# A change to a kernel

A Trainium2 kernel in raw Bass. Each change is traced through the code before it is run; then its result is given, and at the end why.

## The inputs

From the reference program:

~~~python
kernel_name = 'mk_adj_preln_d2_adj_r2_637f2f'
~~~

The reference program's inputs, by name, type and shape:

~~~text
x: float32 [32, 256, 128]
adj: float32 [32, 256, 256]
L0_gnn_weight: float32 [128, 128]
L0_gnn_bias: float32 [128]
L1_gnn_w_se: float32 [3, 128]
L1_gnn_b_se: float32 [3]
L1_gnn_conv1_w: float32 [128, 128, 1]
L1_gnn_bn1_g: float32 [128]
L1_gnn_bn1_b: float32 [128]
L1_gnn_bn1_m: float32 [128]
L1_gnn_bn1_v: float32 [128]
L1_gnn_conv2_w: float32 [128, 128, 17]
L1_gnn_bn2_g: float32 [128]
L1_gnn_bn2_b: float32 [128]
L1_gnn_bn2_m: float32 [128]
L1_gnn_bn2_v: float32 [128]
L1_gnn_w_msg: float32 [128, 128]
L1_gnn_b_msg: float32 [128]
L1_gnn_w_ih: float32 [384, 256]
L1_gnn_b_ih: float32 [384]
L1_gnn_w_hh: float32 [384, 128]
L1_gnn_b_hh: float32 [384]
~~~

## The kernel

This version passes the check below. Parts that the changes do not touch are left out, as marked.

~~~python
from contextlib import ExitStack
import concourse.bass as bass
from concourse import mybir
P = 128
TAPS = 17
HALF = (TAPS + 1) // 2
LN_EPS = 1e-5
BN_EPS = 1e-5
F32 = mybir.dt.float32
F32R = mybir.dt.float32r
ACT = mybir.ActivationFunctionType
ALU = mybir.AluOpType
BN1_G, BN1_B, BN1_M, BN1_V, BN2_G, BN2_B, BN2_M, BN2_V, IH_R, IH_Z, IH_N, HH_R, HH_Z, HH_N = range(14)
ROW_BIAS0, ROW_BMSG = range(2)
A0, A1, AT = 5, 5, 4
S0, S1 = 5, 4
OWN_CONV, OWN_TS, SHARED_CONV = 3 * 2 * (A0 + A1), 3 * 2 * AT, 3 * (2 * AT + S0 + S1 + AT)
def build_program(nc, x, adj, w0_in, w1_in, w2_in, wms_in, wih_in, whh_in, cols_in, rows_in, bse_in, y):
    B, N, D = x.shape
    assert D == P and N == 2 * P and B % 4 == 0
    PAIRS = B // 2
    TILES = 2 * N // P
    NT = N // P
    COLS = 2 * N
    FEATS = bse_in.shape[0]
    MS = P + FEATS
    LAG = 2
    LAST = PAIRS - 1
    W1 = 0
    WHH = W1 + P
    WIH = WHH + 3 * P
    W2 = WIH + 6 * P
    OWN = W2
    OWN_T = OWN + 2 * (A0 + A1) * P
    SUM = OWN_T + 2 * AT * P
    SUM_T = SUM + (S0 + S1) * P
    WEND = SUM_T + AT * P
    QPH = N // 4
    ROW = QPH + 4
    C1PAD = 4
    C1ROW = N + 12
    SROW = QPH + 2
    K_ONE = 3 * FEATS
    K_SQ = K_ONE + 2
    K_RIGHT = 32
    with ExitStack() as ctx:
        def sb(name, shape, dt=F32):
            return ctx.enter_context(nc.sbuf_tensor(name, shape, dt))
        def sem(name):
            return ctx.enter_context(nc.semaphore(name))
        psum = ctx.enter_context(nc.psum_tensor("psum", [P, 8, COLS], F32))
# ... lines 52 to 54 left out
        ps_own_t, ps_nmp = bank[2], bank[2]
# ... lines 56 to 65 left out
        def part_of(stretch, k, count=1):
            return stretch[:, k * COLS:(k + count) * COLS]
# ... lines 68 to 84 left out
        X = [sb(f"X{q}", [P, TILES, P]) for q in range(2)]
        ADJ = [sb(f"ADJ{q}", [P, 2, NT, N]) for q in range(2)]
# ... lines 87 to 103 left out
        RES = [sb(f"RES{d}", [P, TILES, P]) for d in range(3)]
# ... lines 105 to 111 left out
        sums = sb("sums", [P, 5, 2, SROW])
        sums_hi = sb("sums_hi", [P, 5, 4, ROW], F32R)
        sums_lo = sb("sums_lo", [P, 5, 4, ROW], F32R)
        shared_t = part_of(stretch_b, 0)[:, 0:N]
        own = part_of(stretch_b, 2, 2).rearrange("p (f r c) -> p f r c", f=2, r=2)
        shared = part_of(stretch_b, 4).rearrange("p (r c) -> p r c", r=2)
        feats = sb("feats", [P, TILES, FEATS])
        feats_sq = sb("feats_sq", [P, TILES, FEATS])
        norm_sq = sb("norm_sq", [P, TILES])
        k_node = sb("k_node", [P, TILES, 2 * K_RIGHT], F32R)
        kL = sb("kL", [P, COLS], F32R)
        kR = sb("kR", [P, COLS], F32R)
        msg_hi = sb("msg_hi", [P, TILES, P], F32R)
        msg_lo = sb("msg_lo", [P, TILES, P], F32R)
        edges_hi = sb("edges_hi", [P, 2, NT, N], F32R)
        edges_lo = sb("edges_lo", [P, 2, NT, N], F32R)
        cr = part_of(stretch_b, 1)
        xc_hi = sb("xc_hi", [P, COLS], F32R)
        xc_lo = sb("xc_lo", [P, COLS], F32R)
        nmp_hi = [sb(f"nmp_hi{q}", [P, COLS], F32R) for q in range(2)]
        nmp_lo = [sb(f"nmp_lo{q}", [P, COLS], F32R) for q in range(2)]
        msg_b = h0
        kern = sb("kern", [P, 2, NT, N])
        edges = kern
        uT = xn1[:].rearrange("p t d -> p (t d)")
        uT_early = kern[:, 0].rearrange("p m n -> p (m n)")
        half_ghn, tanh_r, tanh_z, n_gate, h_minus_n, yT = (part_of(stretch_a, 1 + k) for k in range(6))
        rg, n_in, z_part = half_ghn, half_ghn, h_minus_n
        OUT = [part_of(stretch_a, 7 + q).rearrange("p (t d) -> p t d", t=TILES) for q in range(2)]
# ... lines 141 to 145 left out
        x_loaded = [sem(f"x_loaded{q}") for q in range(2)]
        adj_loaded = [[sem(f"adj_loaded{q}_{b}") for b in range(2)] for q in range(2)]
        y_stored = [sem(f"y_stored{q}") for q in range(2)]
        adjT_done, u_done, out_done, hT_done = sem("adjT_done"), sem("u_done"), sem("out_done"), sem("hT_done")
        own_done, own_t_done, shared_t_done, conv_done = sem("own_done"), sem("own_t_done"), sem("shared_t_done"), sem("conv_done")
        c1_done, msg_done, kT_done = sem("c1_done"), sem("msg_done"), sem("kT_done")
        kernel_done, nmp_done, ghn_done = sem("kernel_done"), sem("nmp_done"), sem("ghn_done")
        r_done, z_done, gin_done, yT_done = sem("r_done"), sem("z_done"), sem("gin_done"), sem("yT_done")
        nmp_used = sem("nmp_used")
        adjT_copied, h0_ready, uT_ready = sem("adjT_copied"), sem("h0_ready"), sem("uT_ready")
        hT_hi_ready, hT_ready, c1_hi_ready, c1_ready = sem("hT_hi_ready"), sem("hT_ready"), sem("c1_hi_ready"), sem("c1_ready")
        sums_hi_ready, shared_t_ready = sem("sums_hi_ready"), sem("shared_t_ready")
        kL_ready, kern_ready, msg_hi_ready, edges_hi_ready = sem("kL_ready"), sem("kern_ready"), sem("msg_hi_ready"), sem("edges_hi_ready")
        xc_hi_ready, nmp_hi_ready, half_ghn_ready = sem("xc_hi_ready"), sem("nmp_hi_ready"), sem("half_ghn_ready")
        tanh_r_ready, tanh_z_ready, n_ready = sem("tanh_r_ready"), sem("tanh_z_ready"), sem("n_ready")
        stats0_ready = sem("stats0_ready")
        x1_ready = sem("x1_ready")
        stats1_ready, xn1_ready = sem("stats1_ready"), sem("xn1_ready")
        k_node_ready, kR_ready, msg_b_ready, msg_lo_ready = sem("k_node_ready"), sem("kR_ready"), sem("msg_b_ready"), sem("msg_lo_ready")
        edges_ready, sums_lo_ready = sem("edges_ready"), sem("sums_lo_ready")
        own_added, own_t_added, shared_ready = sem("own_added"), sem("own_t_added"), sem("shared_ready")
        cr_ready, xc_lo_ready, nmp_lo_ready = sem("cr_ready"), sem("xc_lo_ready"), sem("nmp_lo_ready")
        rg_ready, n_in_ready, z_part_ready, yT_ready, out_ready = sem("rg_ready"), sem("n_in_ready"), sem("z_part_ready"), sem("yT_ready"), sem("out_ready")
        deg_ready, roots0_ready, scale0_ready, xb_ready = sem("deg_ready"), sem("roots0_ready"), sem("scale0_ready"), sem("xb_ready")
        rstd1_ready, hT_lo_ready, c1_lo_ready = sem("rstd1_ready"), sem("hT_lo_ready"), sem("c1_lo_ready")
        pair_sums_ready, sums_ready = sem("pair_sums_ready"), sem("sums_ready")
        edges_lo_ready, hn_ready = sem("edges_lo_ready"), sem("hn_ready")
        def loads_of(n, q):
            return 8 * (n - q) + 16
        x_pairs = x.rearrange("(n b) (t p) d -> n p (b t) d", b=2, p=P)
        y_pairs = y.rearrange("(n b) (t p) d -> n p (b t) d", b=2, p=P)
        adj_pairs = adj.rearrange("(n b) (t p) m -> n p b t m", b=2, p=P)
        def sweep(eng, step):
            for h in range(4):
                step(h, h % 4)
            steady = (PAIRS - 2 - 4) // 4 * 4
            with eng.Fori(4, 1 + steady, 4) as i:
                for d in range(4):
                    step(i + d, d)
            for h in range(4 + steady, PAIRS + LAG):
                step(h, h % 4)
        def exists(n):
            return not isinstance(n, int) or 0 <= n < PAIRS
        def is_first(n):
            return isinstance(n, int) and n == 0
        def is_last(n):
            return isinstance(n, int) and n == LAST
        def phases(t):
            return t.rearrange("p (n f) -> p f n", f=4)
# ... lines 195 to 197 left out
            def load(n, q):
                for b in range(2):
                    sp.dma_start(ADJ[q][:, b], adj_pairs[n, :, b]).then_inc(adj_loaded[q][b], 16)
                sp.dma_start(X[q][:], x_pairs[n]).then_inc(x_loaded[q], 16)
# ... lines 202 to 213 left out
            def step(h, d):
                if exists(h + 2):
                    sp.wait_ge(adjT_done, 2 * (h + 1))
                    sp.wait_ge(h0_ready, h + 1)
                    sp.wait_ge(xb_ready, h + 1)
                    load(h + 2, d % 2)
                if exists(h - 3):
                    q = (d + 1) % 2
                    sp.wait_ge(out_ready, h - 2)
                    sp.dma_start(y_pairs[h - 3], OUT[q][:]).then_inc(y_stored[q], 16)
# ... lines 224 to 231 left out
        def _(pe):
            def w(part, at, width=P):
                return part[:, at:at + width]
            def product(out, left, right, first, last):
                (lh, ll), (rh, rl) = left, right
                pe.matmul(out, lh, rh, start=first, stop=False)
                pe.matmul(out, ll, rh, start=False, stop=False)
                return pe.matmul(out, lh, rl, start=False, stop=last)
            def weight(at, width=P):
                return w(w_hi, at, width), w(w_lo, at, width)
            def transpose_adj(n, q):
                for b in range(2):
                    pe.wait_ge(adj_loaded[q][b], loads_of(n, q))
                    pe_bank = ps_adjT[b].rearrange("p (m n) -> p m n", m=NT)
                    for mt in range(NT):
                        for nt in range(NT):
                            last = pe.transpose(pe_bank[:, mt, nt * P:(nt + 1) * P],
                                                ADJ[q][:, b, nt, mt * P:(mt + 1) * P], ident[:])
                    last.then_inc(adjT_done, 1)
            def aggregate(n, q, out=ps_u):
                pe.wait_ge(h0_ready, n + 1)
                pe.wait_ge(adjT_copied, TILES * (n + 1))
                for b in range(2):
                    for mt in range(NT):
                        last = pe.matmul(out[:, b * N:(b + 1) * N], h0[:, b * NT + mt, :], adjT[q][:, b, mt, :],
                                         start=mt == 0, stop=mt == NT - 1)
                last.then_inc(u_done, 1)
            def project(n, out=ps_out, rows_of=uT):
                pe.wait_ge(uT_ready, n + 1)
                for t in range(TILES):
                    c = slice(t * P, (t + 1) * P)
                    last = pe.matmul(out[:, c], rows_of[:, c], w0[:], start=True, stop=True)
                last.then_inc(out_done, 1)
            def transpose_h(n):
                pe.wait_ge(xn1_ready, n + 1)
                for t in range(TILES):
                    last = pe.transpose(ps_hT[:, t * P:(t + 1) * P], xn1[:, t, :], ident[:])
                last.then_inc(hT_done, 1)
            def transpose_y(n):
                pe.wait_ge(yT_ready, n + 1)
                for t in range(TILES):
                    last = pe.transpose(ps_yT[:, t * P:(t + 1) * P], yT[:, t * P:(t + 1) * P], ident[:])
                last.then_inc(yT_done, 1)
            def first_conv(n, d):
                pe.wait_ge(hT_hi_ready, n + 1)
                pe.wait_ge(hT_lo_ready, n + 1)
                product(ps_c1, weight(W1), (hT_hi[:, d], hT_lo[:, d]), True, True).then_inc(c1_done, 1)
            def message_inputs(n, d):
                pe.wait_ge(hT_ready, n + 1)
                for t in range(TILES):
                    last = pe.matmul(ps_ms_tiles[:, t // 2, t % 2, :], hT[:, d, t * P:(t + 1) * P], wms[:],
                                     start=True, stop=True)
                last.then_inc(msg_done, 1)
# ... lines 285 to 339 left out
            def transpose_k(n):
                pe.wait_ge(k_node_ready, 7 * (n + 1))
                for b in range(2):
                    last = pe.transpose(ps_kT[:, b * P:(b + 1) * P], k_node[:, b * NT:(b + 1) * NT, :].bitcast(F32), ident[:])
                last.then_inc(kT_done, 1)
            def distances(n):
                pe.wait_ge(kL_ready, NT * (n + 1))
                pe.wait_ge(kR_ready, NT * (n + 1))
                for b in range(2):
                    for mt in range(NT):
                        c = b * N + mt * P
                        last = pe.matmul(ps_kernel[b][:, mt * N:(mt + 1) * N], kL[:, c:c + P], kR[:, b * N:(b + 1) * N],
                                         start=True, stop=True)
                    last.then_inc(kernel_done, 1)
            def messages(n):
                pe.wait_ge(edges_hi_ready, 2 * (n + 1))
                pe.wait_ge(edges_lo_ready, 2 * (n + 1))
                pe.wait_ge(msg_lo_ready, n + 1)
                for b in range(2):
                    for mt in range(NT):
                        t = b * NT + mt
                        last = product(ps_nmp[:, b * N:(b + 1) * N], (msg_hi[:, t, :], msg_lo[:, t, :]),
                                       (edges_hi[:, b, mt, :], edges_lo[:, b, mt, :]), mt == 0, mt == NT - 1)
                last.then_inc(nmp_done, 1)
            def keep_busy(count):
                for _ in range(count):
                    pe.matmul(ps_c1[:, 0:P], ident[:], ident[:], start=True, stop=True)
            pe.wait_ge(ident_ready, 1)
            keep_busy(6)
            transpose_adj(0, 0)
            keep_busy(6)
            pe.wait_ge(adjT_copied, TILES)
            transpose_adj(1, 1)
            aggregate(0, 0)
            pe.wait_ge(weights_in[0], 32)
# ... lines 375 to 383 left out
            def step(h, d):
# ... lines 385 to 389 left out
                def conv(a, b):
                    if q == 1 and exists(h):
                        own_conv(h, a, min(b, OWN_CONV))
                    if q == 0 and exists(n):
                        shared_conv(h, a, min(b, SHARED_CONV))
# ... lines 395 to 424 left out
                if exists(h):
                    pe.wait_ge(msg_b_ready, h + 1)
                    distances(h)
                conv(20, 38)
                if exists(h + 2):
                    pe.wait_ge(kern_ready, 2 * (h + 1))
                    transpose_adj(h + 2, q)
                conv(38, SHARED_CONV)
                if exists(n):
                    if exists(h + 1):
                        pe.wait_ge(x1_ready, h + 2)
                    if is_first(n):
                        pe.wait_ge(gates_lo, 1)
                    product(ps_ghn, weight(WHH + g), hp, True, True).then_inc(ghn_done, 1)
                    if exists(h - 3):
                        pe.wait_ge(out_ready, h - 2)
# ... lines 441 to 451 left out
                if exists(n):
                    if exists(h + 1):
                        pe.wait_ge(hT_ready, h + 2)
                    product(ps_z, weight(WHH + z), hp, True, False)
                    product(ps_z, weight(WIH + 3 * P + z), mp, False, False).then_inc(nmp_used, 1)
                    pe.wait_ge(xc_hi_ready, n + 1)
                    pe.wait_ge(xc_lo_ready, n + 1)
                    product(ps_r, weight(WIH + r), cp, False, True).then_inc(r_done, 1)
                    product(ps_gin, weight(WIH + g), cp, False, True).then_inc(gin_done, 1)
                    product(ps_z, weight(WIH + z), cp, False, True).then_inc(z_done, 1)
            sweep(pe, step)
            for b in range(2):
# ... lines 464 to 469 left out
        def _(act):
# ... lines 471 to 473 left out
            def copy_adj(n, q):
                for b in range(2):
                    act.wait_ge(adjT_done, 2 * n + b + 1)
                    if b == 0:
                        act.wait_ge(roots0_ready, 2 * n)
                    for mt in range(NT):
                        t = b * NT + mt
                        act.activation(adjT[q][:, b, mt, :], ps_adjT[b][:, mt * N:(mt + 1) * N], ACT.Copy,
                                       accum_out=powers0[:, 1, t:t + 1]).then_inc(adjT_copied, 1)
            def relu_h0(n, q):
                act.wait_ge(scale0_ready, 2 * (n + 1))
                for t in range(TILES):
                    last = act.activation(h0[:, t, :], X[q][:, t, :], ACT.Relu, scale=scale0[:, t:t + 1],
                                          bias=shift0[:, t:t + 1])
                last.then_inc(h0_ready, 1)
            def copy_u(n, source=ps_u, out=uT):
                act.wait_ge(u_done, n + 1)
                act.activation(out, source, ACT.Copy).then_inc(uT_ready, 1)
            def relu_h(n, d):
                act.wait_ge(hT_done, n + 1)
                act.activation(hT_hi[:, d], ps_hT, ACT.Relu).then_inc(hT_hi_ready, 1)
                act.activation(hT[:, d], ps_hT, ACT.Relu).then_inc(hT_ready, 1)
            def update_gate(n):
                act.wait_ge(z_done, n + 1)
                act.activation(tanh_z[:], ps_z, ACT.Tanh, bias=gate_bias[:, 1:2],
                               scale=0.5).then_inc(tanh_z_ready, 1)
            def new_state(n):
                act.wait_ge(n_in_ready, n + 1)
                act.activation(n_gate[:], n_in[:], ACT.Tanh, bias=cols[:, IH_N:IH_N + 1]).then_inc(n_ready, 1)
            def split_sums(n, q):
                act.wait_ge(sums_ready, n + 1)
                act.activation(sums_hi[:, :, 2 * q:2 * q + 2, 1:SROW], sums[:, :, :, 0:SROW - 1],
                               ACT.Copy).then_inc(sums_hi_ready, 1)
            def split_xc(n):
                act.wait_ge(cr_ready, n + 1)
                act.activation(xc_hi[:], cr, ACT.Relu).then_inc(xc_hi_ready, 1)
            copy_adj(0, 0)
            relu_h0(0, 0)
            copy_adj(1, 1)
            copy_u(0, ps_u, uT_early)
            act.wait_ge(weights_in[1], 64)
            act.activation(w_hi[:, W1:W2], w_f[:, W1:W2], ACT.Copy).then_inc(plain_hi, 1)
            relu_h0(1, 1)
            act.wait_ge(out_done, 1)
            copy_u(1, ps_u1, uT_early)
            for half in range(2):
                act.wait_ge(own_z_ready, half + 1)
                at = OWN + half * (A0 + A1) * P
                act.activation(w_hi[:, at:at + 2 * A0 * P].rearrange("p (f k o) -> p f k o", f=2, k=A0), own_z[:, half],
                               ACT.Copy).then_inc(own_hi, 1)
                if half == 0:
                    relu_h(0, 0)
            act.wait_ge(vectors_ready, 4)
            act.wait_ge(consts_ready, 14)
            def step(h, d):
# ... lines 529 to 533 left out
                if exists(h):
                    act.wait_ge(c1_done, h + 1)
                    bn1 = dict(scale=bn_scale[:, 0:1], bias=bn_shift[:, 0:1])
                    act.activation(c1_hi[:, :, 2 * q:2 * q + 2, 2:2 + QPH], ps_c1.rearrange("p (b j f) -> p f b j", b=2, f=4),
                                   ACT.Relu, **bn1).then_inc(c1_hi_ready, 1)
                    act.activation(c1[:, :, C1PAD:C1PAD + N], ps_c1.rearrange("p (b n) -> p b n", b=2), ACT.Relu,
                                   **bn1).then_inc(c1_ready, 1)
                if is_first(h):
                    relu_h(h + 1, d + 1)
                elif exists(h + 1):
                    copy_u(h + 1)
                if exists(h):
                    act.wait_ge(kT_done, h + 1)
                    kT = ps_kT[:, 0:2 * P].rearrange("p (b n) -> p b n", b=2)
                    for side, (part, part_ready) in enumerate(((kL, kL_ready), (kR, kR_ready))):
                        for mt in range(NT):
                            at = (2 * mt + side) * K_RIGHT
                            act.activation(part[0:K_RIGHT, :].rearrange("p (b t n) -> p t b n", b=2, t=NT)[:, mt],
                                           kT[at:at + K_RIGHT], ACT.Copy).then_inc(part_ready, 1)
                    act.wait_ge(msg_b_ready, h + 1)
                    act.activation(msg_hi[:], msg_b[:],
                                   ACT.Relu).then_inc(msg_hi_ready, 1)
                if q == 1 and exists(n):
                    split_xc(n)
                if exists(h):
                    for b in range(2):
                        act.wait_ge(kernel_done, 2 * h + b + 1)
                        act.activation(kern[:, b], ps_kernel[b].rearrange("p (m n) -> p m n", m=NT),
                                       ACT.Exp, scale=2.0).then_inc(kern_ready, 1)
                    for b in range(2):
                        act.wait_ge(edges_ready, 2 * h + b + 1)
                        act.activation(edges_hi[:, b], edges[:, b], ACT.Copy).then_inc(edges_hi_ready, 1)
                if exists(h + 2):
                    copy_adj(h + 2, q)
                if is_first(h):
                    act.activation(w_hi[:, OWN_T:SUM].rearrange("p (f k o) -> p f k o", f=2, k=AT), own_f[:, :, 2:2 + 2 * AT:2, :],
                                   ACT.Copy).then_inc(rest_hi, 1)
                    act.activation(w_hi[:, SUM_T:WEND].rearrange("p (k o) -> p k o", k=AT), taps[:, 4:1 + 4 * AT:4, :],
                                   ACT.Copy).then_inc(rest_hi, 1)
                    act.wait_ge(sum_z_ready, 2)
                    act.activation(w_hi[:, SUM:SUM_T].rearrange("p (k o) -> p k o", k=S0 + S1), sum_z[:],
                                   ACT.Copy).then_inc(rest_hi, 1)
                if q == 1 and exists(h):
                    split_sums(h, q)
                if q == 0 and exists(n):
                    act.wait_ge(shared_t_done, h)
# ... lines 580 to 591 left out
                if exists(h):
                    act.wait_ge(nmp_done, h + 1)
                    if exists(n):
                        act.wait_ge(nmp_used, n + 1)
                    act.activation(nmp_hi[q][:], ps_nmp, ACT.Copy).then_inc(nmp_hi_ready, 1)
                if q == 0 and exists(h):
                    if exists(n):
# ... lines 599 to 608 left out
        def _(dve):
            def measure(source, stats, stats_sem):
                for t in range(TILES):
                    dve.bn_stats(stats[:, t, :], source[:, t, :]).then_inc(stats_sem, 1)
            def combine(n, stats, parts, mean, sign, power, stats_sem):
                even, odd = stats[:, :, 0:3], stats[:, :, 3:6]
                dve.wait_ge(stats_sem, 10 * n + 4)
                dve.tensor_tensor(parts[:, :, 0:2], even[:, :, 1:3], odd[:, :, 1:3], ALU.add).then_inc(stats_sem, 1)
                dve.tensor_tensor(parts[:, :, 2], even[:, :, 1], odd[:, :, 1], ALU.subtract).then_inc(stats_sem, 1)
                dve.wait_ge(stats_sem, 10 * n + 6)
                dve.tensor_scalar(mean[:], parts[:, :, 0], 0.5 * sign, None, ALU.mult).then_inc(stats_sem, 1)
# ... lines 620 to 625 left out
            def measure_x(n, q):
                dve.wait_ge(x_loaded[q], loads_of(n, q))
                measure(X[q], stats0, stats0_ready)
            def combine_x(n):
                if exists(n - 1):
                    dve.wait_ge(scale0_ready, 2 * n)
                combine(n, stats0, parts0, mean0, -1, powers0[:, 0, :], stats0_ready)
            def residual0(n, q, d, source=ps_out):
                dve.wait_ge(out_done, n + 1)
                dve.wait_ge(xb_ready, n + 1)
                dve.wait_ge(deg_ready, n + 1)
                for t in range(TILES):
                    last = dve.scalar_tensor_tensor(out=RES[d][:, t, :], in0=source[:, t * P:(t + 1) * P],
                                                    scalar=deg[q][:, t:t + 1], in1=xb[:, t, :],
                                                    op0=ALU.mult, op1=ALU.add)
                last.then_inc(x1_ready, 1)
                dve.wait_ge(x1_ready, n + 1)
                measure(RES[d][:], stats1, stats1_ready)
                combine(n, stats1, parts1, mean1, 1, power1[:], stats1_ready)
            def norm_x1(n, d):
                dve.wait_ge(rstd1_ready, n + 1)
                for t in range(TILES):
                    last = dve.tensor_scalar(xn1[:, t, :], RES[d][:, t, :], mean1[:, t:t + 1], rstd1[:, t:t + 1],
                                             ALU.subtract, ALU.mult)
                last.then_inc(xn1_ready, 1)
            def split_h(n, d):
                dve.wait_ge(hT_ready, n + 1)
                dve.tensor_tensor(hT_lo[:, d], hT[:, d], hT_hi[:, d].bitcast(F32), ALU.subtract).then_inc(hT_lo_ready, 1)
            def both_sides(at, step, *dims):
                whole = k_node[:]
                return bass.AP(whole.tensor, whole.offset + at,
                               [list(whole.ap[0]), [2 * K_RIGHT, TILES], [step, 2]] + [list(d) for d in dims])
# ... lines 658 to 660 left out
            def distance_operands(n):
                k = 7 * n
                dve.wait_ge(msg_done, n + 1)
                dve.tensor_tensor(feats[:].rearrange("p (b t) f -> p b t f", b=2), ps_ms_tiles[:, :, :, P:MS],
                                  bse[:].unsqueeze(1).unsqueeze(1).broadcast_to([P, 2, 2, FEATS]),
                                  ALU.add).then_inc(k_node_ready, 1)
                dve.wait_ge(k_node_ready, k + 1)
                dve.tensor_copy(left_right_hi, feats[:].unsqueeze(2).unsqueeze(2)
                                .broadcast_to([P, TILES, 2, 2, FEATS])).then_inc(k_node_ready, 1)
                dve.tensor_tensor(feats_sq[:], feats[:], feats[:], ALU.mult).then_inc(k_node_ready, 1)
                dve.wait_ge(k_node_ready, k + 3)
                dve.tensor_tensor(left_right_lo, feats[:].unsqueeze(2).broadcast_to([P, TILES, 2, FEATS]),
                                  k_node[:, :, 0:FEATS].bitcast(F32).unsqueeze(2).broadcast_to([P, TILES, 2, FEATS]),
                                  ALU.subtract).then_inc(k_node_ready, 1)
                dve.tensor_reduce(norm_sq[:], feats_sq[:], mybir.AxisListType.X, ALU.add).then_inc(k_node_ready, 1)
                dve.wait_ge(k_node_ready, k + 5)
                both = norm_sq[:].unsqueeze(2).broadcast_to([P, TILES, 2])
                dve.tensor_scalar(left_right_sq_hi, both, -0.5, None, ALU.mult).then_inc(k_node_ready, 1)
# ... lines 679 to 710 left out
            def difference(half):
                dve.wait_ge(own_f_ready, 2)
                dve.tensor_tensor(own_z[:, half], own_f[:, :, 1:1 + 2 * A0:2, :],
                                  own_f[:, :, 2 * half:2 * half + 2 * A0 - 1:2, :], ALU.subtract).then_inc(own_z_ready, 1)
# ... lines 715 to 726 left out
            def split_own():
                for half in range(2):
                    dve.wait_ge(own_hi, half + 1)
                    at = OWN + half * (A0 + A1) * P
                    dve.tensor_tensor(w_lo[:, at:at + 2 * A0 * P].rearrange("p (f k o) -> p f k o", f=2, k=A0), own_z[:, half],
                                      w_hi[:, at:at + 2 * A0 * P].bitcast(F32).rearrange("p (f k o) -> p f k o", f=2, k=A0),
                                      ALU.subtract).then_inc(own_lo, 1)
            def difference_sums():
                for half, count in ((0, S0), (1, S1)):
                    dve.tensor_tensor(sum_z[:, S0 * half:S0 * half + count, :], taps[:, 2:2 + 4 * count - 3:4, :],
                                      taps[:, 4 * half:4 * half + 4 * count - 3:4, :], ALU.subtract).then_inc(sum_z_ready, 1)
            def split_rest():
                dve.wait_ge(rest_hi, 3)
                dve.wait_ge(sum_z_ready, 2)
                dve.tensor_tensor(w_lo[:, OWN_T:SUM].rearrange("p (f k o) -> p f k o", f=2, k=AT), own_f[:, :, 2:2 + 2 * AT:2, :],
                                  w_hi[:, OWN_T:SUM].bitcast(F32).rearrange("p (f k o) -> p f k o", f=2, k=AT),
                                  ALU.subtract).then_inc(rest_lo, 1)
                dve.tensor_tensor(w_lo[:, SUM:SUM_T].rearrange("p (k o) -> p k o", k=S0 + S1), sum_z[:],
                                  w_hi[:, SUM:SUM_T].bitcast(F32).rearrange("p (k o) -> p k o", k=S0 + S1),
                                  ALU.subtract).then_inc(rest_lo, 1)
                dve.tensor_tensor(w_lo[:, SUM_T:WEND].rearrange("p (k o) -> p k o", k=AT), taps[:, 4:1 + 4 * AT:4, :],
                                  w_hi[:, SUM_T:WEND].bitcast(F32).rearrange("p (k o) -> p k o", k=AT),
                                  ALU.subtract).then_inc(rest_lo, 1)
                dve.tensor_tensor(w_lo[:, WHH:W2], w_f[:, WHH:W2], w_hi[:, WHH:W2].bitcast(F32),
                                  ALU.subtract).then_inc(gates_lo, 1)
            def mix(n):
                dve.wait_ge(hn_ready, n + 1)
                dve.wait_ge(tanh_z_ready, n + 1)
                dve.scalar_tensor_tensor(out=z_part[:], in0=tanh_z[:], scalar=1.0, in1=h_minus_n[:],
                                         op0=ALU.add, op1=ALU.mult).then_inc(z_part_ready, 1)
                dve.wait_ge(z_part_ready, n + 1)
                dve.scalar_tensor_tensor(out=yT[:], in0=z_part[:], scalar=0.5, in1=n_gate[:],
                                         op0=ALU.mult, op1=ALU.add).then_inc(yT_ready, 1)
            def finish(n, q, d):
                dve.wait_ge(yT_done, n + 1)
                dve.wait_ge(y_stored[q], loads_of(n, q))
                dve.tensor_tensor(OUT[q][:], ps_yT.rearrange("p (t d) -> p t d", t=TILES), RES[d][:],
                                  ALU.add).then_inc(out_ready, 1)
            def mask(n, q, b):
                dve.wait_ge(kern_ready, 2 * n + b + 1)
                dve.tensor_tensor(edges[:, b], kern[:, b], adjT[q][:, b], ALU.mult).then_inc(edges_ready, 1)
            def add_h(h, d, p):
                dve.wait_ge(own_done, h + p)
                dve.scalar_tensor_tensor(out=own[:, p], in0=ps_own[p].rearrange("p (r c) -> p r c", r=2), scalar=bn_scale[:, 1:2],
                                         in1=hT[:, d - 1:d + 1].rearrange("p q (c r f) -> p f r (q c)", r=2, f=2)[:, p],
                                         op0=ALU.mult, op1=ALU.add).then_inc(own_added, 1)
            def add_own_t(h):
                dve.wait_ge(own_t_done, h)
                dve.wait_ge(own_added, h)
                for p in range(2):
                    dve.scalar_tensor_tensor(out=own[:, p], in0=ps_own_t[:, p * N:(p + 1) * N].unsqueeze(1)
                                             .broadcast_to([P, 2, N]), scalar=bn_scale[:, 1:2], in1=own[:, p],
                                             op0=ALU.mult, op1=ALU.add).then_inc(own_t_added, 1)
            def add_shared(h):
                dve.wait_ge(conv_done, h)
                dve.wait_ge(shared_t_ready, h)
                dve.scalar_tensor_tensor(out=shared[:], in0=ps_sum.rearrange("p (r c) -> p r c", r=2), scalar=bn_scale[:, 1:2],
                                         in1=shared_t.unsqueeze(1).broadcast_to([P, 2, N]),
                                         op0=ALU.mult, op1=ALU.add).then_inc(shared_ready, 2)
            def join(h, n, q):
                dve.wait_ge(shared_ready, h)
                dve.wait_ge(own_t_added, h)
                c = slice(q * 2 * QPH, (q + 1) * 2 * QPH)
                dve.tensor_tensor(cr.rearrange("p (c r f) -> p r f c", r=2, f=2),
                                  shared[:, :, c].unsqueeze(2).broadcast_to([P, 2, 2, 2 * QPH]),
                                  own[:, :, :, c].rearrange("p f r c -> p r f c"), ALU.add).then_inc(cr_ready, 1)
            def split_sums(n, q):
                dve.wait_ge(sums_hi_ready, n + 1)
                dve.tensor_tensor(sums_lo[:, :, 2 * q:2 * q + 2, 1:SROW], sums[:, :, :, 0:SROW - 1],
                                  sums_hi[:, :, 2 * q:2 * q + 2, 1:SROW].bitcast(F32),
                                  ALU.subtract).then_inc(sums_lo_ready, 1)
            def step(h, d):
                q = d % 2
# ... lines 800 to 804 left out
                if exists(h):
                    if exists(h + 1):
                        dve.wait_ge(u_done, h + 2)
                    dve.tensor_tensor(msg_b[:].rearrange("p (b t) d -> p b t d", b=2), ps_ms_tiles[:, :, :, 0:P],
                                      rows[:, ROW_BMSG, :].unsqueeze(1).unsqueeze(1).broadcast_to([P, 2, 2, P]),
                                      ALU.add).then_inc(msg_b_ready, 1)
                if is_first(h):
                    split_h(h + 1, d + 1)
# ... lines 813 to 821 left out
                    add_own_t(h)
                if exists(h):
                    mask(h, q, 0)
                    mask(h, q, 1)
                if is_first(h):
                    difference_sums()
                elif exists(h + 1):
                    if exists(h - 3):
                        dve.wait_ge(out_ready, h - 2)
                    residual0(h + 1, 1 - q, (d + 1) % 4)
                if q == 1 and exists(h):
                    split_sums(h, q)
                if exists(h):
                    dve.wait_ge(msg_hi_ready, h + 1)
                    dve.scalar_tensor_tensor(out=msg_lo[:], in0=msg_b[:], scalar=0.0, in1=msg_hi[:].bitcast(F32),
                                             op0=ALU.max, op1=ALU.subtract).then_inc(msg_lo_ready, 1)
                if q == 0 and exists(n):
                    add_shared(h)
                    join(h, n, 0)
                if exists(h + 1) and not is_first(h):
                    norm_x1(h + 1, (d + 1) % 4)
                if q == 1 and exists(h):
                    add_h(h, d, 0)
                    add_h(h, d, 1)
                if is_first(h - 1):
                    split_rest()
                if exists(n):
                    dve.wait_ge(xc_hi_ready, n + 1)
                    dve.scalar_tensor_tensor(out=xc_lo[:], in0=cr, scalar=0.0, in1=xc_hi[:].bitcast(F32),
                                             op0=ALU.max, op1=ALU.subtract).then_inc(xc_lo_ready, 1)
                if q == 0 and exists(h):
                    split_sums(h, q)
                if exists(h):
                    dve.wait_ge(nmp_hi_ready, h + 1)
                    dve.tensor_tensor(nmp_lo[q][:], ps_nmp, nmp_hi[q][:].bitcast(F32), ALU.subtract).then_inc(nmp_lo_ready, 1)
                if exists(n):
                    dve.wait_ge(half_ghn_ready, n + 1)
# ... lines 859 to 865 left out
            dve.wait_ge(n_ready, PAIRS)
            dve.tensor_tensor(h_minus_n[:], hT[:, LAST % 4], n_gate[:], ALU.subtract).then_inc(hn_ready, 1)
            dve.wait_ge(hn_ready, PAIRS)
            dve.wait_ge(tanh_z_ready, PAIRS)
            dve.scalar_tensor_tensor(out=z_part[:], in0=tanh_z[:], scalar=1.0, in1=h_minus_n[:],
# ... lines 871 to 883 left out
        def _(pool):
            def root_x(n):
                pool.wait_ge(stats0_ready, 10 * (n + 1))
                pool.tensor_tensor(roots0[:, 0, :], powers0[:, 0, :], minus_half[:], ALU.pow).then_inc(roots0_ready, 1)
            def root_degree(n, q):
                pool.wait_ge(adjT_copied, TILES * (n + 1))
                pool.tensor_tensor(roots0[:, 1, :], powers0[:, 1, :], minus_half[:], ALU.pow).then_inc(roots0_ready, 1)
                pool.wait_ge(roots0_ready, 2 * (n + 1))
                pool.tensor_tensor(scale0[:], roots0[:, 0, :], roots0[:, 1, :], ALU.mult).then_inc(scale0_ready, 1)
                pool.wait_ge(scale0_ready, 2 * n + 1)
                pool.tensor_tensor(shift0[:], mean0[:], scale0[:], ALU.mult).then_inc(scale0_ready, 1)
                pool.tensor_copy(deg[q][:], roots0[:, 1, :]).then_inc(deg_ready, 1)
            def bias_x(n, q):
                pool.wait_ge(x_loaded[q], loads_of(n, q))
                pool.tensor_tensor(xb[:], X[q][:], rows[:, ROW_BIAS0, :].unsqueeze(1).broadcast_to([P, TILES, P]),
                                   ALU.add).then_inc(xb_ready, 1)
            def root_x1(n):
                pool.wait_ge(stats1_ready, 10 * (n + 1))
                pool.tensor_tensor(rstd1[:], power1[:], minus_half[:], ALU.pow).then_inc(rstd1_ready, 1)
            def split_h(n, d):
                pool.wait_ge(hT_ready, n + 1)
                pool.tensor_tensor(hT_lo[:, d], hT[:, d], hT_hi[:, d].bitcast(F32), ALU.subtract).then_inc(hT_lo_ready, 1)
            pool.memset(ident[:], 0.0).then_inc(pool_prep, 1)
            pool.wait_ge(pool_prep, 1)
# ... lines 908 to 922 left out
            pool.tensor_tensor(bn_shift[:], cols[:, BN1_B:BN2_B + 1:BN2_B - BN1_B], bn_shift[:],
                               ALU.subtract).then_inc(vectors_ready, 1)
            pool.tensor_tensor(gate_bias[:, 0:2], cols[:, IH_R:IH_Z + 1], cols[:, HH_R:HH_Z + 1],
                               ALU.add).then_inc(pool_prep, 1)
# ... lines 927 to 942 left out
            def nodes(at, *dims):
                return bass.AP(whole.tensor, whole.offset + at, [list(whole.ap[0])] + [list(dim) for dim in dims])
            def subtract_n(n, d):
                pool.wait_ge(n_ready, n + 1)
                pool.tensor_tensor(h_minus_n[:], hT[:, d], n_gate[:], ALU.subtract).then_inc(hn_ready, 1)
            def add_pairs(n):
                if exists(n - 1):
                    pool.wait_ge(sums_lo_ready, n)
                first, rows_of = (C1ROW, 2), (4, SROW)
                pool.tensor_tensor(sums[:, 0:2], nodes(2, (1, 2), first, rows_of), nodes(4, (1, 2), first, rows_of),
                                   ALU.add).then_inc(pair_sums_ready, 1)
                pool.tensor_tensor(sums[:, 2:4], nodes(1, (2, 2), first, rows_of), nodes(2, (2, 2), first, rows_of),
                                   ALU.add).then_inc(pair_sums_ready, 1)
                pool.wait_ge(pair_sums_ready, 2 * (n + 1))
                pool.tensor_tensor(sums[:, 4, :, 0:SROW - 1], sums[:, 2, :, 1:SROW], sums[:, 3, :, 0:SROW - 1],
                                   ALU.add).then_inc(sums_ready, 1)
            def step(h, d):
# ... lines 960 to 962 left out
                    pool.wait_ge(yT_ready, h - 2)
                if exists(h):
                    pool.wait_ge(k_node_ready, 7 * (h + 1))
                    pool.wait_ge(c1_ready, h + 1)
                    pool.tensor_tensor(c1_lo[:, :, 2 * q:2 * q + 2, 2:2 + QPH],
                                       c1[:, :, C1PAD:C1PAD + N].rearrange("p b (j f) -> p f b j", f=4),
                                       c1_hi[:, :, 2 * q:2 * q + 2, 2:2 + QPH].bitcast(F32),
                                       ALU.subtract).then_inc(c1_lo_ready, 1)
                if exists(h + 2):
                    root_x(h + 2)
                if exists(h):
                    add_pairs(h)
                    for b in range(2):
                        pool.wait_ge(edges_hi_ready, 2 * h + b + 1)
                        pool.tensor_tensor(edges_lo[:, b], edges[:, b], edges_hi[:, b].bitcast(F32),
                                           ALU.subtract).then_inc(edges_lo_ready, 1)
                if exists(h + 1) and not is_first(h):
                    root_x1(h + 1)
                    pool.wait_ge(xn1_ready, h + 2)
                if is_first(h):
                    pool.wait_ge(msg_lo_ready, 1)
                if exists(h + 2):
                    root_degree(h + 2, q)
                if exists(h + 1) and not is_first(h):
                    split_h(h + 1, (d + 1) % 4)
                if exists(h + 2):
                    bias_x(h + 2, q)
            sweep(pool, step)
def kernel(x, adj, L0_gnn_weight, L0_gnn_bias, L1_gnn_w_se, L1_gnn_b_se, L1_gnn_conv1_w, L1_gnn_bn1_g, L1_gnn_bn1_b,
           L1_gnn_bn1_m, L1_gnn_bn1_v, L1_gnn_conv2_w, L1_gnn_bn2_g, L1_gnn_bn2_b, L1_gnn_bn2_m, L1_gnn_bn2_v,
           L1_gnn_w_msg, L1_gnn_b_msg, L1_gnn_w_ih, L1_gnn_b_ih, L1_gnn_w_hh, L1_gnn_b_hh):
    import numpy as np
    import concourse.bacc as bacc
    from concourse.bass_utils import run_bass_kernel_spmd
    def a(v):
        return np.asarray(v)
# ... lines 999 to 1021 left out
    args = [nc.dram_tensor(name, list(v.shape), mybir.dt.from_np(v.dtype), kind="ExternalInput").ap()
            for name, v in arrays.items()]
    out = nc.dram_tensor("out_y", list(arrays["in_x"].shape), F32, kind="ExternalOutput").ap()
# ... lines 1025 to 1028 left out
~~~

## The check

Each version is built for the chip and then run in the instruction-level simulator with its race detector on. The run must end, and the outputs must be finite and agree with the reference within bounds. A version can fail by a data race, a semaphore race, a deadlock, NaN or inf, wrong values, a read of memory that it has not written, or a refusal by the build. The simulator fills memory that was never written with NaN and refuses most reads of bytes that still belong to an earlier tile. The race detector takes semaphore waits and drains, with what follows from them, as order. Queue order serves between TensorE's matmuls and transposes, except in the row-tile case below; on another engine it does not order a compute instruction's write after an earlier compute instruction's read, whatever the distance. It also counts as data races, when nothing orders them, two engines on one PSUM bank and 32-partition quadrant, reads included; two matmuls from different row tiles of one tiling mode into one bank and quadrant; and two Pool instructions in which different Q7 cores both read or both write the same 16 partitions, the cores being counted from each operand's start partition. A wait on an engine's compute instruction covers its earlier compute instructions. Most reads of SBUF or PSUM bytes last written under another tensor's name are refused, padding included.

## Change 1, to the kernel above

~~~diff
--- before.py
+++ after.py
@@ -121,10 +121,7 @@
         k_node = sb("k_node", [P, TILES, 2 * K_RIGHT], F32R)
         kL = sb("kL", [P, COLS], F32R)
         kR = sb("kR", [P, COLS], F32R)
-        msg_hi = sb("msg_hi", [P, TILES, P], F32R)
-        msg_lo = sb("msg_lo", [P, TILES, P], F32R)
-        edges_hi = sb("edges_hi", [P, 2, NT, N], F32R)
-        edges_lo = sb("edges_lo", [P, 2, NT, N], F32R)
+        msg = sb("msg", [P, TILES, P])
         cr = part_of(stretch_b, 1)
         xc_hi = sb("xc_hi", [P, COLS], F32R)
         xc_lo = sb("xc_lo", [P, COLS], F32R)
@@ -155,13 +152,13 @@
         adjT_copied, h0_ready, uT_ready = sem("adjT_copied"), sem("h0_ready"), sem("uT_ready")
         hT_hi_ready, hT_ready, c1_hi_ready, c1_ready = sem("hT_hi_ready"), sem("hT_ready"), sem("c1_hi_ready"), sem("c1_ready")
         sums_hi_ready, shared_t_ready = sem("sums_hi_ready"), sem("shared_t_ready")
-        kL_ready, kern_ready, msg_hi_ready, edges_hi_ready = sem("kL_ready"), sem("kern_ready"), sem("msg_hi_ready"), sem("edges_hi_ready")
+        kL_ready, kern_ready, msg_ready = sem("kL_ready"), sem("kern_ready"), sem("msg_ready")
         xc_hi_ready, nmp_hi_ready, half_ghn_ready = sem("xc_hi_ready"), sem("nmp_hi_ready"), sem("half_ghn_ready")
         tanh_r_ready, tanh_z_ready, n_ready = sem("tanh_r_ready"), sem("tanh_z_ready"), sem("n_ready")
         stats0_ready = sem("stats0_ready")
         x1_ready = sem("x1_ready")
         stats1_ready, xn1_ready = sem("stats1_ready"), sem("xn1_ready")
-        k_node_ready, kR_ready, msg_b_ready, msg_lo_ready = sem("k_node_ready"), sem("kR_ready"), sem("msg_b_ready"), sem("msg_lo_ready")
+        k_node_ready, kR_ready, msg_b_ready = sem("k_node_ready"), sem("kR_ready"), sem("msg_b_ready")
         edges_ready, sums_lo_ready = sem("edges_ready"), sem("sums_lo_ready")
         own_added, own_t_added, shared_ready = sem("own_added"), sem("own_t_added"), sem("shared_ready")
         cr_ready, xc_lo_ready, nmp_lo_ready = sem("cr_ready"), sem("xc_lo_ready"), sem("nmp_lo_ready")
@@ -169,7 +166,7 @@
         deg_ready, roots0_ready, scale0_ready, xb_ready = sem("deg_ready"), sem("roots0_ready"), sem("scale0_ready"), sem("xb_ready")
         rstd1_ready, hT_lo_ready, c1_lo_ready = sem("rstd1_ready"), sem("hT_lo_ready"), sem("c1_lo_ready")
         pair_sums_ready, sums_ready = sem("pair_sums_ready"), sem("sums_ready")
-        edges_lo_ready, hn_ready = sem("edges_lo_ready"), sem("hn_ready")
+        hn_ready = sem("hn_ready")
         def loads_of(n, q):
             return 8 * (n - q) + 16
         x_pairs = x.rearrange("(n b) (t p) d -> n p (b t) d", b=2, p=P)
@@ -352,14 +349,12 @@
                                          start=True, stop=True)
                     last.then_inc(kernel_done, 1)
             def messages(n):
-                pe.wait_ge(edges_hi_ready, 2 * (n + 1))
-                pe.wait_ge(edges_lo_ready, 2 * (n + 1))
-                pe.wait_ge(msg_lo_ready, n + 1)
+                pe.wait_ge(msg_ready, n + 1)
+                pe.wait_ge(edges_ready, 2 * (n + 1))
                 for b in range(2):
                     for mt in range(NT):
-                        t = b * NT + mt
-                        last = product(ps_nmp[:, b * N:(b + 1) * N], (msg_hi[:, t, :], msg_lo[:, t, :]),
-                                       (edges_hi[:, b, mt, :], edges_lo[:, b, mt, :]), mt == 0, mt == NT - 1)
+                        last = pe.matmul(ps_nmp[:, b * N:(b + 1) * N], msg[:, b * NT + mt, :], edges[:, b, mt, :],
+                                         start=mt == 0, stop=mt == NT - 1)
                 last.then_inc(nmp_done, 1)
             def keep_busy(count):
                 for _ in range(count):
@@ -551,8 +546,7 @@
                             act.activation(part[0:K_RIGHT, :].rearrange("p (b t n) -> p t b n", b=2, t=NT)[:, mt],
                                            kT[at:at + K_RIGHT], ACT.Copy).then_inc(part_ready, 1)
                     act.wait_ge(msg_b_ready, h + 1)
-                    act.activation(msg_hi[:], msg_b[:],
-                                   ACT.Relu).then_inc(msg_hi_ready, 1)
+                    act.activation(msg[:], msg_b[:], ACT.Relu).then_inc(msg_ready, 1)
                 if q == 1 and exists(n):
                     split_xc(n)
                 if exists(h):
@@ -560,10 +554,9 @@
                         act.wait_ge(kernel_done, 2 * h + b + 1)
                         act.activation(kern[:, b], ps_kernel[b].rearrange("p (m n) -> p m n", m=NT),
                                        ACT.Exp, scale=2.0).then_inc(kern_ready, 1)
-                    for b in range(2):
-                        act.wait_ge(edges_ready, 2 * h + b + 1)
-                        act.activation(edges_hi[:, b], edges[:, b], ACT.Copy).then_inc(edges_hi_ready, 1)
                 if exists(h + 2):
+                    if exists(h):
+                        act.wait_ge(edges_ready, 2 * (h + 1))
                     copy_adj(h + 2, q)
                 if is_first(h):
                     act.activation(w_hi[:, OWN_T:SUM].rearrange("p (f k o) -> p f k o", f=2, k=AT), own_f[:, :, 2:2 + 2 * AT:2, :],
@@ -831,10 +824,6 @@
                     residual0(h + 1, 1 - q, (d + 1) % 4)
                 if q == 1 and exists(h):
                     split_sums(h, q)
-                if exists(h):
-                    dve.wait_ge(msg_hi_ready, h + 1)
-                    dve.scalar_tensor_tensor(out=msg_lo[:], in0=msg_b[:], scalar=0.0, in1=msg_hi[:].bitcast(F32),
-                                             op0=ALU.max, op1=ALU.subtract).then_inc(msg_lo_ready, 1)
                 if q == 0 and exists(n):
                     add_shared(h)
                     join(h, n, 0)
@@ -972,15 +961,9 @@
                     root_x(h + 2)
                 if exists(h):
                     add_pairs(h)
-                    for b in range(2):
-                        pool.wait_ge(edges_hi_ready, 2 * h + b + 1)
-                        pool.tensor_tensor(edges_lo[:, b], edges[:, b], edges_hi[:, b].bitcast(F32),
-                                           ALU.subtract).then_inc(edges_lo_ready, 1)
                 if exists(h + 1) and not is_first(h):
                     root_x1(h + 1)
                     pool.wait_ge(xn1_ready, h + 2)
-                if is_first(h):
-                    pool.wait_ge(msg_lo_ready, 1)
                 if exists(h + 2):
                     root_degree(h + 2, q)
                 if exists(h + 1) and not is_first(h):
~~~

### Trace

1. Inventory, in diff order.
   - Allocations: `msg_hi`, `msg_lo`, `edges_hi`, `edges_lo` go; fp32 `msg` (2 KiB per partition) arrives. SBUF use falls.
   - Semaphores: `msg_hi_ready`, `edges_hi_ready`, `msg_lo_ready`, `edges_lo_ready` go; `msg_ready` arrives.
   - `messages`: waits on `msg_ready` and `edges_ready`, then 4 fp32 matmuls into `ps_nmp` (bank 2) instead of 12 F32R ones.
   - ACT: the Relu writes `msg`; the edges copies go; `edges_ready` is awaited before `copy_adj(h + 2, q)`.
   - DVE: `msg_lo` and its wait go.
   - Pool: `edges_lo`, its waits, and the first-step `msg_lo_ready` wait go.

2. Operands and values. `msg` is F32 and `edges = kern` is F32, both in SBUF with 128 partitions, N = 256 columns, 1 KiB of output. Both operands share a dtype, as in the fp32 `aggregate`. Relu of `msg_b` equals the former hi + lo sum, and the dropped lo×lo term is now included, so precision does not fall. For b=0, mt runs 0,1 with start on 0; then b=1 does the same on disjoint columns. The Trainium skill's PSUM page says `first_mm` clears the whole bank's bits, but b=0's group has ended by then and its data stays.

3. Does PE read finished data? `msg_ready` rises once per h, so h+1 is exact. `mask` increments `edges_ready` once per b: 2 at h=0, 22 at h=10, 2·PAIRS at LAST. Exp writes `kern`, DVE waits on `kern_ready` 2n+b+1 and multiplies in place. RAW is closed.

4. Is the new PE read of `kern` overwritten early? Exp for h+1 is the next writer. ACT executes `act.wait_ge(nmp_done, h + 1)` in every existing step h, and that increment sits on the last message matmul. The same wait protects `msg` from the Relu of h+1. At h=0 the wait is for 1, at LAST for PAIRS.

5. `adjT[q]`: the old ACT waits on `edges_ready` ordered `mask(h)` before `copy_adj(h+2, q)`. The added `act.wait_ge(edges_ready, 2 * (h + 1))` restores this; at h=0 it asks for 2, before pair 2 overwrites `adjT[0]`. Cycle? `mask(h)` needs `kern_ready`, which ACT issued earlier, and formerly ACT blocked on the same masks at about that point. No new cycle is visible.

6. `msg_b = h0`. ACT reads it in the Relu, and `relu_h0(h+2)` (call site left out) later writes it on the same engine. Queue order does not suffice for that pair. Chain: Relu, then Exp with `kern_ready`; a wait on Exp covers the earlier Relu; DVE masks after that wait; ACT waits on `edges_ready` before `copy_adj`. `relu_h0(h+2)` also waits on `scale0_ready` 2(h+3), produced by Pool after `adjT_copied` 4(h+3), so it cannot precede that copy. The removed first-step `msg_lo_ready` wait protected DVE's read of `msg_b`, which no longer exists.

7. `msg_b` written by DVE at h+1 against ACT's read at h: the lost `msg_hi_ready` wait ordered this. DVE's `kern_ready` wait in `mask(h)` covers the Relu too, even at LAST, where no `u_done` wait exists.

8. Pool lost its `edges_hi_ready` waits. Later Pool writes:
   - `deg[q]` for h+2 against `residual0(h)`: `adjT_copied` implies `edges_ready` of h, and DVE's `residual0(h)` lies before `mask(h)`.
   - `scale0` and `shift0` against `relu_h0(h+1)`: a wait on the later ACT copies covers it.
   - `xb` at h ≥ 1: `xn1_ready` h+2 follows `residual0(h+1)`. At h=0 the DVE prologue is left out, but `is_first` skips `residual0(1)` in the step, so it lies earlier; mask(0), ACT and `adjT_copied` 12 cover it.
   - `roots0[:, 1]` against the previous `deg` copy, a Pool write after a Pool read: `residual0(h+1)` waited on `deg_ready` h+2, and the same chains return to Pool.
   - `hT_lo` slot d+1: `hT_ready` h+2 comes through PE's `transpose_h(h+1)`, after the gate products of step h−1.
   All operands start at partition 0, so Q7 core shares do not shift.

9. Bank 2. `messages(h)` overwrites a bank that DVE reads in `add_own_t(h)` and in `nmp_lo` of h−1. Formerly `msg_lo_ready` covered these. `edges_ready` comes from `mask`, which follows `add_own_t(h)` and all of step h−1 on DVE. ACT's `nmp_hi` of h−1 precedes the Relu behind `msg_ready`. No two-engine overlap arises here.

10. The last two steps lack `copy_adj`, hence lack ACT's direct `edges_ready` wait. What can ACT write before `nmp_done`? `half_ghn` aliases `n_in`, which ACT itself read in `new_state`; the exact lines (580–591) are left out. At LAST−1, `ghn_done` follows PE's `x1_ready` h+2, hence DVE past `mask(h)`, so the old order survives. At LAST (q=1), ACT's `split_sums` waits on `sums_ready` PAIRS, which Pool gives after `yT_ready` h−2, itself after `n_ready` of pair h−3. `sums_hi` overwrites follow `kernel_done`, which covers the prior step's convolutions. At PAIRS, ACT has passed `nmp_done` PAIRS, which includes every mask.

11. Other DVE same-engine pairs: `join` overwrites `cr` after the previous `xc_lo` read. PE consumed `xc_lo` in the prior step, and for the `join` of even steps `kernel_done` to `kern_ready` (or `conv_done` at PAIRS) brings that order back. The removed wait is not needed.

12. PE's lost `edges_lo_ready` and `msg_lo_ready` also implied progress of Pool and DVE. Pool never touches PSUM; what PE reads from Pool, `c1_lo` and `hT_lo`, has its own semaphores. `first_conv` shows its wait; the convolution waits and the step's message placement (own_conv, shared_conv, step) are left out and stay the residual uncertainty.

13. Weighing: no fault follows from the printed lines. The riskiest new access is PE reading `kern` directly while ACT will refill it, closed by `act.wait_ge(nmp_done, h + 1)`; the next is the `adjT` overwrite, closed by the added `edges_ready` wait. The forecast is a pass.

Verdict before the run: it passes the check (chance of passing: 86 in 100).

### Result

The version passed the check. It also gave the right result on a Trainium2 chip.

## Why change 1 passed

A near version failed with a data race:

~~~text
RaceCondition: Single-core race (core 0)
WRITE(adjT0) without proper synchronization with prior op READ(adjT0) which is DVE instruction #104, but this WRITE is only synchronized with DVE instructions through #90.
Prior Instruction I-3088 : DVE TensorTensor wait:S[kern_ready]>=1 out=[dt.float32@kern_set:[[1024, 128], [1, 512]]] in=[dt.float32@kern_set:[[1024, 128], [1, 512]], dt.float32@adjT0_set:[[1024, 128], [1, 512]]] op=AluOpType.mult  update:S[edges_ready]++1
[cut]
~~~

From that version to this one:

~~~diff
--- before.py
+++ after.py
@@ -556,4 +556,6 @@
                                        ACT.Exp, scale=2.0).then_inc(kern_ready, 1)
                 if exists(h + 2):
+                    if exists(h):
+                        act.wait_ge(edges_ready, 2 * (h + 1))
                     copy_adj(h + 2, q)
                 if is_first(h):
~~~

The weakest place was `adjT[q]`. `mask(h)` on DVE reads it, and `copy_adj(h + 2, q)` on ACT overwrites the same slot. The old kernel ordered the two by the ACT loop over `edges_ready` that fed `edges_hi`, and change 1 deletes that loop.

The remaining waits do not replace it. `adjT_done` comes from PE, whose `pe.wait_ge(kern_ready, 2 * (h + 1))` leads back to ACT's own Exp. `roots0_ready` at 2n is met by Pool's roots of earlier pairs. Neither needs the mask.

The added `act.wait_ge(edges_ready, 2 * (h + 1))` does. At h=0 it asks for 2, so both masks have read `adjT[0]`.

The near version differs only in lacking that wait. Its message names the pair's read: a DVE multiply waiting on `kern_ready` >= 1, reading `adjT0` and incrementing `edges_ready`, so `mask(0, 0, 0)`. The write was ordered only through DVE #90, while the read is #104. The writer is not printed; likely it is the first ACT copy of `copy_adj(2, 0)`.

The deciding rule is in the check: semaphore waits and what follows from them give order across engines. The direct PE read of `kern` is kept safe by `act.wait_ge(nmp_done, h + 1)`, reached before the next Exp. The chip also gave the right result.

The trace in hindsight. The forecast was right. Step 5 decided it; its wait for 2 at h=0 is what the near version lacks, and the chains in steps 6 and 8 rest on it too.

Step 10 is loose in "The last two steps lack `copy_adj`": `exists(h + 2)` fails for four steps, PAIRS−2 to PAIRS+1; two of them have an existing h.

Step 12 is false in "what PE reads from Pool, `c1_lo` and `hT_lo`": PE also reads `ident`, which Pool's memset writes, behind `ident_ready`.

Steps 6, 10 and 12 leaned on left-out lines (the `relu_h0` call, ACT's `half_ghn`, the convolution waits), and step 8 on the DVE prologue. The pass settles those doubts for the simulated run; the chip result is a correct output, not a proof of each order.

To carry over. When a change deletes a copy stage together with its semaphore waits, check which later writes on that engine those waits also ordered, here the refill of `adjT[q]` after DVE's `mask`, and whether the remaining waits reach that reader.
